# A change to a kernel

A Trainium2 kernel in raw Bass. Each change is traced through the code before it is run; then its result is given, and at the end why.

## The inputs

From the reference program:

~~~python
kernel_name = 'mk_perceiver_d1_seqx_r2_a6c956'
~~~

The reference program's inputs, by name, type and shape:

~~~text
x: float32 [8, 64, 512]
ctx_1024: float32 [8, 1601, 512]
L0_xattn_Wq: float32 [512, 512]
L0_xattn_bq: float32 [512]
L0_xattn_Wk: float32 [512, 512]
L0_xattn_bk: float32 [512]
L0_xattn_Wv: float32 [512, 512]
L0_xattn_bv: float32 [512]
L0_xattn_ln_gamma: float32 [512]
L0_xattn_ln_beta: float32 [512]
L0_attn_q_weight: float32 [512, 16, 32]
L0_attn_v_weight: float32 [512, 16, 32]
L0_attn_out_w: float32 [512, 512]
L0_attn_out_b: float32 [512]
L0_ffn_w_q: float32 [512, 512]
L0_ffn_w_k: float32 [512, 512]
L0_ffn_w_gate: float32 [512, 64]
L0_ffn_value_experts: float32 [8, 8, 512, 64]
L0_ffn_output_experts: float32 [8, 8, 64, 512]
~~~

## The kernel

This version passes the check below. Parts that the changes do not touch are left out, as marked.

~~~python
from contextlib import ExitStack
from math import sqrt
import concourse.bass as bass
from concourse import mybir
F32 = mybir.dt.float32
F32R = mybir.dt.float32r
BF16 = mybir.dt.bfloat16
ALU = mybir.AluOpType
ACT = mybir.ActivationFunctionType
AX_X = mybir.AxisListType.X
P = 128
MASKED = -1e30
LN_EPS = 1e-5
def perceiver_block(nc, a, out):
    B, S, D = a["x"].shape
    T = a["ctx_1024"].shape[1]
    N = B * S
    KC = D // P
    NT = N // P
    ROWS = 4
    CH = T // (P * ROWS)
    REM = T - CH * P * ROWS
    NSLOT = CH * ROWS + 1
# ... lines 24 to 27 left out
    NE = 8
# ... lines 29 to 34 left out
    with ExitStack() as ctx:
        def sb(name, shape, dt=F32):
            return ctx.enter_context(nc.sbuf_tensor(name, shape, dt))
        def sem(name):
            return ctx.enter_context(nc.semaphore(name))
        raw = sb("raw", [P, NSLOT, D])
        hi = sb("hi", [P, NSLOT, D], F32R)
        lo = sb("lo", [P, NSLOT, D], F32R)
# ... lines 43 to 45 left out
        g32 = sb("g32", [P, KC, D])
        mb = sb("mb", [P, KC, D])
        wk = sb("wk", [P, KC, D])
        kv = sb("kv", [P, B, D])
# ... lines 50 to 52 left out
        gh = sb("gh", [P, KC, D], F32R)
        gl = sb("gl", [P, KC, D], F32R)
# ... lines 55 to 64 left out
        cb = sb("cb", [P, KC, P])
# ... lines 66 to 81 left out
        cross = par
        g32f, ghf, glf = (t[:, :, :].rearrange("p k n -> p (k n)") for t in (g32, gh, gl))
        left, right, srow = raw[0:64, 12, :], raw[0:64, 11, :], raw[:, 10, :]
        wv_again = raw[:, 4:8, :]
        wv_raw = sx[:, 4:8, :]
        z = sx[:, 0:4, :]
        tmp = raw[:, 9:11, :]
        wg_raw = raw[:, 8, :].rearrange("p (k n) -> p k n", n=P)
        wg_hi = hi[:, 8, :].rearrange("p (k n) -> p k n", n=P)
        wg_lo = lo[:, 8, :].rearrange("p (k n) -> p k n", n=P)
# ... lines 92 to 96 left out
        gate_rep = [wk, g32]
# ... lines 98 to 101 left out
        gsc = raw[:, 11, :].rearrange("p (r n) -> p r n", r=2)
# ... lines 103 to 106 left out
        gmax = sb("gmax", [P, NT * H2])
        acc = ctx.enter_context(nc.psum_tensor("acc", [P, 3, 512], F32))
        mir = ctx.enter_context(nc.psum_tensor("mir", [P, 3, 512], F32))
        bank = [acc[:, n, :] for n in range(3)] + [mir[:, n, :] for n in range(3)] + [
# ... lines 111 to 116 stand in the diff
        c_mm, c_done, ld_bq = sem("c_mm"), sem("c_done"), sem("ld_bq")
        s_stats, s_aggr, s_var, s_rstd, s_norm = (
            [sem(f"{s}{n}") for n in range(4)] for s in ("s_stats", "s_aggr", "s_var", "s_rstd", "s_norm"))
        xT_mm, xT_hi, xT_lo = sem("xT_mm"), sem("xT_hi"), sem("xT_lo")
        w_hi, w_lo = sem("w_hi"), sem("w_lo")
        q_mm, q_done = sem("q_mm"), sem("q_done")
        ctx_hi, ctx_lo, ctx_sum, sum_out = (sem(s) for s in ("ctx_hi", "ctx_lo", "ctx_sum", "sum_out"))
        gram_mm, cr_act, cr_dve, g_up, mir_mm, g_add, gt_mm, gh_done, gl_done = (
            sem(s) for s in ("gram_mm", "cr_act", "cr_dve", "g_up", "mir_mm", "g_add", "gt_mm", "gh_done", "gl_done"))
        m_mm, m_done, kv_mm, kv_done = (sem(s) for s in ("m_mm", "m_done", "kv_mm", "kv_done"))
        half_ones, s_mm, srow_done, sT_mm, s_done, r_mm, pick_done = (
            sem(s) for s in ("half_ones", "s_mm", "srow_done", "sT_mm", "s_done", "r_mm", "pick_done"))
        bk_near, rk_near, rv_sum, right_near, rb_done, r2_mm, r2_done = (
            sem(s) for s in ("bk_near", "rk_near", "rv_sum", "right_near", "rb_done", "r2_mm", "r2_done"))
        att_mm, y_done, xb_done, z_done, x1_done, ob_done = (
            sem(s) for s in ("att_mm", "y_done", "xb_done", "z_done", "x1_done", "ob_done"))
        qq_done, qq_hi, qq_lo, vv_mm, vv_done, ones_done = (sem(s) for s in ("qq_done", "qq_hi", "qq_lo", "vv_mm", "vv_done", "ones_done"))
        d_mm, d_exp, d_kept, sqb_mm, sqb_done, nv_mm, sv_mm, num_out, sv_rz, rep_mm, sv_done = (
            sem(s) for s in ("d_mm", "d_exp", "d_kept", "sqb_mm", "sqb_done", "nv_mm", "sv_mm", "num_out", "sv_rz", "rep_mm", "sv_done"))
        lg_mm, mx_done, nm_done, e_done, eT_mm, eT_done = (
            sem(s) for s in ("lg_mm", "mx_done", "nm_done", "e_done", "eT_mm", "eT_done"))
        pT_mm, pT_hi, pT_lo, op_mm, x2_done = (sem(s) for s in ("pT_mm", "pT_hi", "pT_lo", "op_mm", "x2_done"))
        k_done, wg_hi_done, wg_lo_done, gl_mm, gT_done, gl2_mm, ge_done, g_step, gm_done = (
            sem(s) for s in ("k_done", "wg_hi_done", "wg_lo_done", "gl_mm", "gT_done", "gl2_mm", "ge_done", "g_step", "gm_done"))
        gmT_mm, gmT_done, gm_stored = (sem(s) for s in ("gmT_mm", "gmT_done", "gm_stored"))
        ld_rep = [sem("ld_rep0"), sem("ld_rep1")]
        ones64_done = sem("ones64_done")
        v_zero, v_mm, v_gated, v_added = (sem(s) for s in ("v_zero", "v_mm", "v_gated", "v_added"))
        den_mm, rden_done, rr_done, num_mm, oT_done = (sem(s) for s in ("den_mm", "rden_done", "rr_done", "num_mm", "oT_done"))
        o_mul, o_hi, o_lo, out_mm, fin, st_out = (sem(s) for s in ("o_mul", "o_hi", "o_lo", "out_mm", "fin", "st_out"))
# ... lines 147 to 165 left out
        def lower(t):
            return t[:, P:16 * P].rearrange("p (m n) -> p m n", m=3)[:, :, 2 * P:4 * P]
# ... lines 168 to 175 left out
        def head_block(t, c, j):
            return t[D1 * j:D1 * j + D1, D1 * c:D1 * c + D1]
        def by_head_of(t):
            return t.rearrange("p (c j d) -> p c j d", j=4, d=D1)
        def spread_heads(t):
            return t[:, 0:P].rearrange("p (c d) -> p c d", d=D1).unsqueeze(2).broadcast_to([P, KC, 4, D1])
        near_heads = headmask[:, :].rearrange("p (j d) -> p j d", d=D1).unsqueeze(1).broadcast_to([P, KC, 4, D1])
        def right_of(b):
            return raw[0:64, 4 + b, :] if b < B - 1 else psum_tmp[0:64, :]
# ... lines 185 to 193 left out
        def near_of(h):
            return kv[:, h % 12, :] if h % 12 < 8 else sx[:, h % 12 - 4, :]
# ... lines 196 to 199 left out
        def three(pe, dst, wh, wl, xh, xl, first, last):
            pe.matmul(dst, wh, xh, start=first, stop=False)
# ... lines 202 to 204 left out
        def _(sp):
            def load_ctx(b, c):
                r, k = chunk(c)
                if c < CH:
                    src = a["ctx_1024"][b, c * P * ROWS:(c + 1) * P * ROWS, :].rearrange("(p r) d -> p r d", r=ROWS)
# ... lines 210 to 216 stand in the diff
            load_ctx(0, 3)
            sp.dma_start(mb[:, :, :], blocks(a["WqT"])).then_inc(ld_wq, 16)
            sp.dma_start(bq[:, :], a["bq"].rearrange("(k p) -> p k", p=P), allow_slow_non_contiguous=True).then_inc(ld_bq, 16)
            sp.dma_start(kv[:, 0:4, :], blocks(a["qw"])).then_inc(ld_qv, 16)
            sp.dma_start(kv[:, 4:8, :], blocks(a["vw"])).then_inc(ld_qv, 16)
            def next_ctx(b, c):
                sp.wait_ge(ctx_sum, b * NADD + (SUMMED[c] - NADD))
                load_ctx(b, c)
            next_ctx(1, 0)
            sp.dma_start(wv_raw, blocks(a["WvT"])).then_inc(ld_wv, 16)
            next_ctx(1, 1)
            sp.dma_start(wk[:, :, :], blocks(a["WkT"])).then_inc(ld_wk, 16)
            next_ctx(1, 2)
            next_ctx(1, 3)
            with sp.Fori(2, B) as b:
                for c in range(CH + 1):
                    next_ctx(b, c)
            sp.wait_ge(ctx_lo, 4 * B)
            sp.wait_ge(ctx_sum, NADD * B)
            sp.dma_start(wv_again, blocks(a["WvT"])).then_inc(ld_wv2, 16)
            sp.dma_start(left[0:32, :], a["bk"].rearrange("(o d) -> o d", o=1).broadcast_to([32, D])).then_inc(ld_bk, 16)
            sp.dma_start(right, a["bv"].rearrange("(o d) -> o d", o=1).broadcast_to([64, D])).then_inc(ld_bv, 16)
            sp.dma_start(raw[:, half(0), :], blocks(a["qw"])).then_inc(ld_w[0], 16)
            sp.wait_ge(mir_mm, B)
            sp.wait_ge(g_add, 5 * B)
            for t, name in ((gamma, "gamma"), (beta, "beta"), (out_b, "out_b")):
                sp.dma_start(t, a[name].rearrange("(o d) -> o d", o=1).broadcast_to([P, D])).then_inc(ld_par, 16)
            sp.wait_ge(kv_mm, B)
            sp.dma_start(raw[:, half(1), :], blocks(a["owT"])).then_inc(ld_w[1], 16)
            sp.wait_ge(wg_hi_done, 1)
            sp.dma_start(wg_raw[:, :, 0:H2 * NE], blocks(a["wg"])).then_inc(ld_wg, 16)
            sp.wait_ge(w_lo, 3)
            sp.dma_start(raw[:, half(0), :], blocks(a["wq2"])).then_inc(ld_w[0], 16)
            sp.wait_ge(w_lo, 4)
            sp.dma_start(raw[:, half(1), :], blocks(a["wk2"])).then_inc(ld_w[1], 16)
            def load_expert(name, e, before):
                sp.wait_ge(w_lo, before)
                sp.dma_start(raw[:, half(e % 2), :], blocks(a[name][e])).then_inc(ld_w[e % 2], 16)
# ... lines 255 to 269 left out
            for e in range(NE):
                load_expert("oe", e, 5 + NE + e)
                if e >= 2:
                    if e == 2:
                        sp.wait_ge(rr_done, 1)
                    else:
                        sp.wait_ge(o_mul, parts(e - 2))
                    load_gates(e)
            outv = out.rearrange("b s d -> (b s) d").rearrange("(i p) d -> p i d", p=P)
            for i in range(NT):
                sp.wait_ge(fin, i + 1)
                sp.dma_start(outv[:, i, :], xres[:, i, :]).then_inc(st_out, 16)
            sp.wait_ge(st_out, 16 * NT)
        @block.gpsimd
        def _(pool):
            pool.memset(ident[:, :], 0.0).then_inc(consts, 1)
            pool.memset(identb[:, :], 0.0).then_inc(consts, 1)
            pool.memset(headmask[:, :], 1.0).then_inc(consts, 1)
            pool.memset(samepos[:, :], 0.0).then_inc(consts, 1)
            pool.memset(causal[:, :], 0.0).then_inc(consts, 1)
            pool.memset(ones[:, :], 1.0).then_inc(consts, 1)
# ... lines 291 to 298 left out
            pool.memset(expo[:, :], -0.5).then_inc(consts, 1)
            pool.memset(neghalf[:, :].bitcast(F32), -0.5).then_inc(consts, 1)
            tie4 = tie[:, :].rearrange("p (g e) -> p g e", e=NE)
            for e in range(NE):
                pool.memset(tie4[:, :, e], float(NE - e)).then_inc(consts, 1)
            pool.wait_ge(consts, 8 + NE)
            for m in (ident, identb):
                pool.affine_select(out=m[:, :], in_=m[:, :], compare_op=ALU.not_equal, fill=1.0, base=0,
                                   pattern=[[-1, P]], channel_multiplier=1).then_inc(consts, 1)
            hm = headmask[:, :].rearrange("p (h d) -> p h d", d=D1)
            pool.affine_select(out=hm, in_=hm, compare_op=ALU.is_ge, fill=0.0, base=0,
                               pattern=[[-D1, 4], [0, D1]], channel_multiplier=1).then_inc(consts, 1)
            pool.wait_ge(consts, 11 + NE)
            pool.affine_select(out=hm, in_=hm, compare_op=ALU.is_ge, fill=0.0, base=D1 - 1,
                               pattern=[[D1, 4], [0, D1]], channel_multiplier=-1).then_inc(consts, 1)
            def rstd_of(n, i):
                pool.wait_ge(s_var[n], i + 1)
                pool.tensor_tensor(rstd[:, i:i + 1], vareps[:, i:i + 1], expo[:, 0:1], ALU.pow).then_inc(s_rstd[n], 1)
            def sums(b, first):
# ... lines 318 to 324 stand in the diff
                    elif not first:
# ... lines 326 to 332 stand in the diff
                                       ALU.add).then_inc(ctx_sum, 1)
                    n += 1
            def masks():
# ... lines 336 to 354 left out
            with pool.Fori(1, B) as b:
# ... lines 356 to 384 left out
                    v = vals[:, i, :, :]
                    pool.tensor_tensor(v, v, tmp[:, i % 2, :].rearrange("p (h k) -> p h k", k=D2), ALU.add).then_inc(v_added, 1)
            with pool.Fori(0, NE) as e:
# ... lines 388 to 395 stand in the diff
                r, k = chunk(c)
                act.wait_ge(ld_ctx[c], b * 16 + 16)
# ... lines 398 to 425 stand in the diff
                               ACT.Copy).then_inc(gh_done, 1)
                act.activation(upper(ghf, 5 * P), upper(g32f, 5 * P), ACT.Copy).then_inc(gh_done, 1)
                act.activation(last_block(ghf), last_block(g32f), ACT.Copy).then_inc(gh_done, 1)
            def m_copy(b, ms=range(KC)):
# ... lines 430 to 456 stand in the diff
            m_copy(B - 2, (0,))
            act.wait_ge(sT_mm, 1)
            act.activation(scol[:, :, :].rearrange("p k (b r) -> p k b r", r=4),
                           bank[7][:, :].rearrange("p (k b r) -> p k b r", k=KC, b=B)[:, :, :, 0:4], ACT.Copy).then_inc(s_done, 1)
            m_copy(B - 2, (1,))
            w_high(W_Q1, 0, 1)
            m_copy(B - 2, (2,))
            def right_part(b):
                act.wait_ge(right_near, 1)
                act.activation(right_of(b), right, ACT.Copy, scale=batch_of[:, b:b + 1]).then_inc(rb_done, 1)
# ... lines 467 to 473 stand in the diff
            def xT_pair_high(n, h):
                for k in range(KC):
                    act.wait_ge(xT_mm, KC + KC * h + k + 1)
                    act.activation(gh[:, k, pair(h)], bank[xT_bank(n, k)][:, pair(h)], ACT.Copy).then_inc(xT_hi, 1)
# ... lines 478 to 482 left out
            for k in range(KC):
                act.wait_ge(q_mm, KC + k + 1)
                act.activation(regroup(qT[:, k, :]), q1_bank(k)[:, :].rearrange("p (t g q) -> p t g q", g=NG, q=16),
                               ACT.Copy).then_inc(q_done, 1)
# ... lines 487 to 489 left out
                act.activation(wvh[:, k, :], xn[:, k, :], ACT.Copy).then_inc(qq_hi, 1)
            act.wait_ge(sqb_mm, 1)
            act.activation(sqb[:, :, :], bank[3][:, 0:NG * H1].rearrange("p (g h) -> p g h", h=H1), ACT.Copy,
                           scale=-INV1).then_inc(sqb_done, 1)
            act.wait_ge(sqb_done, 1)
            def nearness(h):
# ... lines 496 to 498 left out
                for g in range(NG):
                    cols = slice(g * P, (g + 1) * P)
                    act.activation(near_of(h)[:, cols], bank[h % 6][:, cols], ACT.Exp,
                                   bias=sqb[:, g, h:h + 1], scale=2.0 * INV1).then_inc(d_exp, 1)
            def near_high(c):
                act.wait_ge(sv_done, c + 1)
                act.activation(wvh[:, c, :], mb[:, c, :], ACT.Copy).then_inc(pT_hi, 1)
            def near_out(c):
# ... lines 507 to 509 left out
                act.activation(xn[:, c % 2, :], num[:, :], ACT.Copy).then_inc(num_out, 1)
# ... lines 511 to 539 left out
            act.activation(gateT[0:H2 * NE, :], bank[0][0:H2 * NE, :], ACT.Copy).then_inc(gT_done, 1)
            for k in range(KC):
                act.wait_ge(q_mm, 2 * KC + k + 1)
                act.activation(qT[:, k, :], bank[4 + k][:, :], ACT.Copy, scale=SCALE2).then_inc(q_done, 1)
# ... lines 544 to 547 left out
            act.wait_ge(q_mm, 4 * KC)
            w_high(W_VE + 1, 1, 3)
            def expert_high(w, used):
                act.wait_ge(ld_w[w % 2], 16 * (3 + w // 2))
                act.wait_ge(used[0], used[1])
                act.activation(hi[:, half(w % 2), :], raw[:, half(w % 2), :], ACT.Copy).then_inc(w_hi, 1)
            for e in range(NE):
# ... lines 555 to 559 left out
                if e == 0:
                    act.wait_ge(gmT_mm, 1)
                    act.activation(gmT, bank[2][0:H2 * NE, :], ACT.Copy).then_inc(gmT_done, 1)
            def o_high(e, i):
                act.wait_ge(o_mul, NT * e + i + 1)
                act.activation((wvh, gh)[e][:, :, of_tile(i)], o_buf[e][:, :, of_tile(i)], ACT.Copy).then_inc(o_hi, 1)
# ... lines 566 to 572 left out
            for e in range(2, NE):
                expert_high(NE + e, (out_mm, e - 1))
                act.wait_ge(o_mul, parts(e))
                act.activation((wvh, gh)[e % 2][:, :, :], o_buf[e % 2][:, :, :], ACT.Copy).then_inc(o_hi, 1)
        @block.tensor
# ... lines 578 to 589 stand in the diff
                    pe.wait_ge(s_norm[(None, 2, 3)[n]], i + 1)
                    for k in range(KC):
                        mm = pe.transpose(bank[k][:, i * P:(i + 1) * P], xn[:, i, k * P:(k + 1) * P], ident[:, :])
                        if i == NT - 1:
                            mm.then_inc(xT_mm, 1)
            def first_transposes(part):
                if part == 0:
                    pe.wait_ge(consts, 12 + NE)
                else:
                    pe.wait_ge(xT_lo, 2)
                for k in (2 * part, 2 * part + 1):
                    for i in range(NT):
                        pe.wait_ge(s_norm[0], i + 1)
                        mm = pe.transpose(bank[xT_bank(0, k)][:, i * P:(i + 1) * P], xn[:, i, k * P:(k + 1) * P], ident[:, :])
                    mm.then_inc(xT_mm, 1)
# ... lines 605 to 615 stand in the diff
                    mm.then_inc(q_mm, 1)
            def project(wh, wl, banks, n):
                for c in range(KC):
                    for k in range(KC):
                        if c == 0:
                            pe.wait_ge(xT_lo, KC * (n + n // 2) + k + 1)
                        cols = slice(c * P, (c + 1) * P)
                        mm = three(pe, bank[banks + c][:, :], wh[:, k, cols], wl[:, k, cols],
# ... lines 624 to 638 stand in the diff
                        w = hi[0:kk, t, block[0]]
                        pe.matmul(acc[:, 0, 0:3 * P], w, hb[:, 0:3, :], start=start, stop=False, skip_group_check=True)
                        pe.matmul(acc[:, 0, P:3 * P], w, lb[:, 1:3, :], start=False, stop=stop, skip_group_check=True)
                        pe.matmul(mir[:, 2, 0:2 * P], w, lb[:, 0:4:3, :], start=start, stop=stop, skip_group_check=True)
                        w = hi[0:kk, t, block[1]]
                        pe.matmul(acc[:, 1, 0:3 * P], w, hb[:, 1:4, :], start=start, stop=False, skip_group_check=True)
                        pe.matmul(acc[:, 1, P:3 * P], w, lb[:, 2:4, :], start=False, stop=stop, skip_group_check=True)
# ... lines 646 to 652 stand in the diff
                        pe.matmul(acc[:, 2, 2 * P:4 * P], w, hb[:, 0:4:3, :], start=False, stop=stop, skip_group_check=True)
                        mm = pe.matmul(mir[:, 1, :], w, lb, start=start, stop=stop, skip_group_check=True)
                    mm.then_inc(gram_mm, 1)
            def mirror(b):
                pe.wait_ge(cr_act, b * 2 + 2)
                pe.wait_ge(cr_dve, b + 1)
                c2, c3 = cross[:, 0, :], cross[:, 1, :]
                blk = lambda row, n: row[:, n * P:(n + 1) * P]
                c01 = cross[:, 2, :]
                for m, row in enumerate(((blk(c01, 0), blk(c01, 2), blk(c2, 0)),
                                         (blk(c01, 3), blk(c2, 1), blk(c3, 1)),
                                         (blk(c2, 2), blk(c3, 2), blk(c01, 1), blk(c3, 3)))):
                    for n, src in enumerate(row):
                        mm = pe.transpose(mir[:, m, n * P:(n + 1) * P], src, ident[:, :])
                mm.then_inc(mir_mm, 1)
            def g_transposes(b):
                pe.wait_ge(g_add, b * 5 + 5)
                for n, (row, col) in enumerate(((3, 0), (0, 1), (0, 2), (1, 2), (1, 3), (2, 3))):
                    mm = pe.transpose(mir[:, n // 4, (n % 4) * P:(n % 4 + 1) * P], g32[:, row, col * P:(col + 1) * P], ident[:, :])
                mm.then_inc(gt_mm, 1)
            def m_part(b, m, first):
                if first and m == 0:
                    pe.wait_ge(w_lo, 2)
                    pe.wait_ge(q_done, KC)
# ... lines 677 to 684 stand in the diff
                    pe.wait_ge(m_done, b * 4 + m - 1)
                for k in range(KC):
                    rows = slice(m * P, (m + 1) * P)
                    mm = three(pe, bank[6 + m % 2][:, :], gh[:, k, rows], gl[:, k, rows], wvh[:, k, :], wvl[:, k, :],
                               k == 0, k == KC - 1)
                mm.then_inc(m_mm, 1)
            def kv_part(b):
                pe.wait_ge(m_done, b * 4 + 4)
                last = isinstance(b, int) and b == B - 1
                if last:
                    pe.wait_ge(rb_done, B)
                for c in range(KC):
                    for k in range(KC):
                        for j in range(4):
                            cols = slice(c * P + D1 * j, c * P + D1 * j + D1)
                            mm = pe.matmul(head_block(bank[6], c, j), wk[:, k, cols], mb[:, k, cols],
                                           start=(k == 0 and not (last and c)), stop=(k == KC - 1 and not last), skip_group_check=last)
                if last:
                    for c in range(KC):
                        for j in range(4):
                            cols = slice(c * P + D1 * j, c * P + D1 * j + D1)
                            mm = pe.matmul(head_block(bank[6], c, j), left[:, cols], right_of(b)[:, cols],
                                           start=False, stop=True, skip_group_check=True)
                mm.then_inc(kv_mm, 1)
            def kv_of(b, first, halfway, between):
                m_part(b, 0, first)
                m_part(b, 1, first)
                halfway()
                m_part(b, 2, first)
                m_part(b, 3, first)
# ... lines 715 to 725 stand in the diff
                gram(b, False)
                kv_of(b - 1, False, lambda: mirror(b), lambda: g_transposes(b))
            gram(B - 1, False)
            def row_sums():
# ... lines 730 to 742 left out
            def sum_rows():
                pe.wait_ge(g_up, 2 * B)
# ... lines 745 to 750 left out
            def rank2(b):
# ... lines 752 to 757 left out
                for c in range(KC):
                    cols = slice(c * P, (c + 1) * P)
                    mm = pe.matmul(bank[1 + b % 2][:, cols], left[:, cols], right_of(b)[:, cols], start=True, stop=True)
                mm.then_inc(r2_mm, 1)
            def attend(i):
                if i == 0:
                    pe.wait_ge(mir_mm, B)
                    pe.wait_ge(g_add, 5 * B)
# ... lines 766 to 773 left out
                for c in range(KC):
                    for b in (2 * i, 2 * i + 1):
                        cols = slice(c * P, (c + 1) * P)
# ... lines 777 to 807 left out
            def project_1(n):
                for c in range(KC):
                    if n == 0:
                        pe.wait_ge(y_done, (3, 2, 0, 4)[c])
                    for k in range(KC):
                        if c == 0:
                            pe.wait_ge(xT_lo, KC + KC * n + k + 1)
                        cols = slice(c * P, (c + 1) * P)
# ... lines 816 to 951 left out
            def queries_keys(w, c, b):
                for k in range(KC):
                    cols = slice(c * P, (c + 1) * P)
# ... lines 955 to 1031 left out
            def output_products(e):
                pe.wait_ge(w_lo, e + (7 + NE))
                bh, bl = ((wvh, wvl), (gh, gl))[e % 2]
                for i in range(NT):
# ... lines 1036 to 1041 left out
                    elif i == 0:
                        pe.wait_ge(o_lo, parts(e))
                    for k in range(KC):
                        rows = slice(i * P, (i + 1) * P)
                        mm = three(pe, bank[4 + i][:, :], bh[:, k, rows], bl[:, k, rows], hi[:, 4 * (e % 2) + k, :],
                                   lo[:, 4 * (e % 2) + k, :], e == 0 and k == 0, e == NE - 1 and k == KC - 1)
# ... lines 1048 to 1054 left out
        def _(dve):
# ... lines 1056 to 1060 left out
                dve.wait_ge(s_aggr[n], i + 1)
                dve.tensor_scalar(vareps[:, i:i + 1], mv[:, i, 1:2], LN_EPS, None, ALU.add).then_inc(s_var[n], 1)
            def norm_back(n, i):
                src = xn if n == 1 else xres
# ... lines 1065 to 1072 stand in the diff
                dve.wait_ge(q_mm, k + 1)
                dve.tensor_scalar(qT[:, k, :], bank[6 + k % 2][:, :], bq[:, k:k + 1], INV1, ALU.add, ALU.mult).then_inc(q_done, 1)
            def ctx_low(b, c):
                r, k = chunk(c)
                dve.wait_ge(ctx_hi, b * 4 + c + 1)
                dve.tensor_tensor(lo[0:k, r, :], raw[0:k, r, :], hi[0:k, r, :].bitcast(F32), ALU.subtract).then_inc(ctx_lo, 1)
            def cross_copy(b, first):
                dve.wait_ge(gram_mm, b * 4 + 4)
                if not first:
                    dve.wait_ge(mir_mm, b)
                dve.tensor_copy(cross[:, 2, :], mir[:, 2, :]).then_inc(cr_dve, 1)
            def g_sums(b, first):
                dve.wait_ge(g_up, b * 2 + 2)
                dve.wait_ge(cr_act, b * 2 + 2)
                dve.wait_ge(cr_dve, b + 1)
                g = g32f[:, 0:10 * P].rearrange("p (m n) -> p m n", m=2)[:, :, 0:P]
                dve.tensor_tensor(g, g, cross[:, 2, :].rearrange("p (m n) -> p m n", n=P)[:, 0:4:3, :], ALU.add).then_inc(g_add, 1)
                g = g32[:, 2, 2 * P:4 * P]
                dve.tensor_tensor(g, g, cross[:, 0, 2 * P:4 * P], ALU.add).then_inc(g_add, 1)
                g = g32[:, 3, :].rearrange("p (m n) -> p m n", n=P)[:, 0:4:3, :]
                dve.tensor_tensor(g, g, cross[:, 1, :].rearrange("p (m n) -> p m n", n=P)[:, 0:4:3, :], ALU.add).then_inc(g_add, 1)
                dve.wait_ge(g_add, b * 5 + 3)
                dve.wait_ge(mir_mm, b + 1)
                g = upper(g32f, 5 * P)
                dve.tensor_tensor(g, g, mir[:, :, 0:3 * P], ALU.add).then_inc(g_add, 1)
                g = last_block(g32f)
                dve.tensor_tensor(g, g, mir[:, 2, 3 * P:4 * P], ALU.add).then_inc(g_add, 1)
            def gl_low(b):
                dve.wait_ge(gh_done, b * 3 + 1)
                dve.tensor_tensor(lower(glf), mir[:, 0:2, :].rearrange("p m n -> p (m n)")[:, 0:6 * P].rearrange("p (m n) -> p m n", m=3),
                                  lower(ghf).bitcast(F32), ALU.subtract).then_inc(gl_done, 1)
                dve.wait_ge(g_add, b * 5 + 5)
                dve.wait_ge(gh_done, b * 3 + 3)
                dve.tensor_tensor(upper(glf, 5 * P), upper(g32f, 5 * P), upper(ghf, 5 * P).bitcast(F32), ALU.subtract).then_inc(gl_done, 1)
                dve.tensor_tensor(last_block(glf), last_block(g32f), last_block(ghf).bitcast(F32), ALU.subtract).then_inc(gl_done, 1)
            def kv_copy(b):
                dve.wait_ge(kv_mm, b + 1)
                dve.tensor_tensor(by_head_of(kv[:, b, :]), spread_heads(bank[6]), near_heads, ALU.mult).then_inc(kv_done, 1)
# ... lines 1111 to 1150 stand in the diff
                ctx_low(b + 1, 0)
                sum_copy(b)
                g_sums(b, False)
                gl_low(b)
                kv_copy(b - 1)
            for c in range(1, 4):
                ctx_low(B - 1, c)
            def w_low(n, slot):
                dve.wait_ge(w_hi, n + 3)
                dve.tensor_tensor(lo[:, half(slot), :], raw[:, half(slot), :], hi[:, half(slot), :].bitcast(F32),
                                  ALU.subtract).then_inc(w_lo, 1)
            sum_copy(B - 1)
            cross_copy(B - 1, False)
            g_sums(B - 1, False)
            dve.wait_ge(ld_bk, 16)
            top, low = slice(0, 32), slice(32, 64)
            dve.tensor_tensor(by_tile(left[top, :]), by_tile(left[top, :]), near4(top), ALU.mult).then_inc(bk_near, 1)
# ... lines 1168 to 1170 left out
            dve.scalar_tensor_tensor(out=right[top, :], in0=right[top, :], scalar=float(T), in1=bank[0][top, :],
                                     op0=ALU.mult, op1=ALU.add).then_inc(rv_sum, 1)
            dve.tensor_tensor(by_tile(left[low, :]), by_tile(bank[0][low, :]), near4(low), ALU.mult).then_inc(rk_near, 1)
            dve.wait_ge(rv_sum, 1)
            dve.wait_ge(pick_done, 3)
            dve.tensor_tensor(by_tile(right), by_tile(right), near4(slice(0, 64)), ALU.mult).then_inc(right_near, 1)
            gl_low(B - 1)
            kv_copy(B - 2)
            def rank2_add(b):
                dve.wait_ge(r2_mm, b + 1)
                dve.wait_ge(kv_done, b + 1)
                dve.tensor_tensor(kv[:, b, :], kv[:, b, :], bank[1 + b % 2][:, :], ALU.add).then_inc(r2_done, 1)
# ... lines 1183 to 1403 left out
def kernel(x, ctx_1024, L0_xattn_Wq, L0_xattn_bq, L0_xattn_Wk, L0_xattn_bk, L0_xattn_Wv, L0_xattn_bv,
# ... lines 1405 to 1409 left out
    D = x.shape[-1]
# ... lines 1411 to 1432 left out
~~~

## The check

Each version is built for the chip and then run in the instruction-level simulator with its race detector on. The run must end, and the outputs must be finite and agree with the reference within bounds. A version can fail by a data race, a semaphore race, a deadlock, NaN or inf, wrong values, a read of memory that it has not written, or a refusal by the build. The simulator fills memory that was never written with NaN and refuses most reads of bytes that still belong to an earlier tile. The race detector takes semaphore waits and drains, with what follows from them, as order. Queue order serves between TensorE's matmuls and transposes, except in the row-tile case below; on another engine it does not order a compute instruction's write after an earlier compute instruction's read, whatever the distance. It also counts as data races, when nothing orders them, two engines on one PSUM bank and 32-partition quadrant, reads included; two matmuls from different row tiles of one tiling mode into one bank and quadrant; and two Pool instructions in which different Q7 cores both read or both write the same 16 partitions, the cores being counted from each operand's start partition. A wait on an engine's compute instruction covers its earlier compute instructions. Most reads of SBUF or PSUM bytes last written under another tensor's name are refused, padding included.

## Change 1, to the kernel above

~~~diff
--- before.py
+++ after.py
@@ -111,6 +111,8 @@
             ctx.enter_context(nc.psum_tensor(f"bank{n}", [P, 512], F32)) for n in (6, 7)]
         ld_x, ld_qv, ld_wq, ld_wv, ld_wk, ld_par = (sem(s) for s in ("ld_x", "ld_qv", "ld_wq", "ld_wv", "ld_wk", "ld_par"))
         ld_ctx = [sem(f"ld_ctx{c}") for c in range(CH + 1)]
+        ld_first = [sem(f"ld_first{t}") for t in range(ROWS - 1)]
+        first_hi, first_lo = sem("first_hi"), sem("first_lo")
         ld_bk, ld_bv, ld_wv2, ld_wg = (sem(s) for s in ("ld_bk", "ld_bv", "ld_wv2", "ld_wg"))
         ld_w = [sem("ld_w0"), sem("ld_w1")]
         consts, bfconst = sem("consts"), sem("bfconst")
@@ -210,7 +212,9 @@
                 else:
                     src = a["ctx_1024"][b, CH * P * ROWS:T, :].rearrange("p (r d) -> p r d", r=1)
                 sp.dma_start(raw[0:k, r, :], src).then_inc(ld_ctx[c], 16)
-            load_ctx(0, 0)
+            for t in range(ROWS):
+                sp.dma_start(raw[:, t:t + 1, :], a["ctx_1024"][0, 0:P * ROWS, :].rearrange("(p r) d -> p r d", r=ROWS)[:, t:t + 1, :]
+                             ).then_inc(ld_first[t] if t < ROWS - 1 else ld_ctx[0], 16)
             load_ctx(0, 1)
             sp.dma_start(xres[:, :, :], a["x"].rearrange("b s d -> (b s) d").rearrange("(i p) d -> p i d", p=P)).then_inc(ld_x, 16)
             load_ctx(0, 2)
@@ -318,7 +322,11 @@
                 n = 0
                 for t in range(1, NSLOT):
                     c, k = (t // ROWS, P) if t < CH * ROWS else (CH, REM)
-                    if t % ROWS == 0 or t == 1:
+                    if first and t == 1:
+                        pool.wait_ge(ld_first[0], 16)
+                    if first and t < ROWS - 1:
+                        pool.wait_ge(ld_first[t], 16)
+                    elif t % ROWS == 0 or t == 1 or first and t == ROWS - 1:
                         pool.wait_ge(ld_ctx[c], b * 16 + 16)
                     if t > 1:
                         pool.wait_ge(ctx_sum, b * NADD + n)
@@ -326,7 +334,7 @@
                         pool.wait_ge(sum_out, b)
                     if t in SUMMED:
                         pool.wait_ge(ctx_lo, b * 4 + c + 1)
-                    if first and t == ROWS:
+                    if first and t == 2 * ROWS:
                         for i in range(NT):
                             rstd_of(0, i)
                     pool.tensor_tensor(psum_tmp[0:k, :], (raw[:, 0, :] if t == 1 else psum_tmp[0:k, :]), raw[0:k, t, :],
@@ -388,8 +396,8 @@
                 add_values(e)
         @block.scalar
         def _(act):
-            def xT_high(n):
-                for k in range(KC):
+            def xT_high(n, ks=range(KC)):
+                for k in ks:
                     act.wait_ge(xT_mm, KC * (n + n // 2) + k + 1)
                     act.activation(gh[:, k, :], bank[xT_bank(n, k)][:, :], ACT.Copy).then_inc(xT_hi, 1)
             def ctx_high(b, c, first):
@@ -398,28 +406,32 @@
                 if not first:
                     act.wait_ge(gram_mm, b * 4 + c - 3)
                 act.activation(hi[0:k, r, :], raw[0:k, r, :], ACT.Copy).then_inc(ctx_hi, 1)
-            def cross_rows(b, first):
+            def first_high(c, t):
+                if c == 0 and t < ROWS - 1:
+                    act.wait_ge(ld_first[t], 16)
+                else:
+                    act.wait_ge(ld_ctx[c], 16)
+                r = ROWS * c + t
+                act.activation(hi[:, r, :], raw[:, r, :], ACT.Copy).then_inc(first_hi if t < ROWS - 1 else ctx_hi, 1)
+            def cross_rows(b):
                 act.wait_ge(gram_mm, b * 4 + 4)
-                if not first:
-                    act.wait_ge(mir_mm, b)
-                    act.wait_ge(g_add, b * 5)
+                act.wait_ge(mir_mm, b)
+                act.wait_ge(g_add, b * 5)
                 for m in range(2):
                     act.activation(cross[:, m, :], bank[3 + m][:, :], ACT.Copy).then_inc(cr_act, 1)
                 if isinstance(b, int) and b == B - 1:
                     act.wait_ge(s_mm, 1)
                     act.activation(srow, bank[7][:, :], ACT.Copy).then_inc(srow_done, 1)
-                if not first:
-                    act.wait_ge(gh_done, b * 3)
-                    act.wait_ge(gl_done, b * 3)
-                    act.wait_ge(gt_mm, b)
+                act.wait_ge(gh_done, b * 3)
+                act.wait_ge(gl_done, b * 3)
+                act.wait_ge(gt_mm, b)
+                upper_copy()
+            def upper_copy():
                 act.activation(upper(g32f, 5 * P), acc[:, :, 0:3 * P], ACT.Copy).then_inc(g_up, 1)
                 act.activation(last_block(g32f), acc[:, 2, 3 * P:4 * P], ACT.Copy).then_inc(g_up, 1)
-            def gh_high(b, first):
-                if first:
-                    act.wait_ge(q_mm, KC)
-                else:
-                    act.wait_ge(m_mm, b * 4)
-                    act.wait_ge(gl_done, b * 3)
+            def gh_high(b):
+                act.wait_ge(m_mm, b * 4)
+                act.wait_ge(gl_done, b * 3)
                 act.wait_ge(g_add, b * 5 + 5)
                 act.wait_ge(gt_mm, b + 1)
                 act.activation(lower(ghf), mir[:, 0:2, :].rearrange("p m n -> p (m n)")[:, 0:6 * P].rearrange("p (m n) -> p m n", m=3),
@@ -430,27 +442,45 @@
                 for m in ms:
                     act.wait_ge(m_mm, b * 4 + m + 1)
                     act.activation(mb[:, m, :], bank[6 + m % 2][:, :], ACT.Copy).then_inc(m_done, 1)
-            for c in range(4):
-                ctx_high(0, c, True)
+            for c in range(3):
+                for t in range(ROWS):
+                    first_high(c, t)
+            ctx_high(0, 3, True)
             act.wait_ge(ld_wq, 16)
             act.activation(wvh[:, :, :], mb[:, :, :], ACT.Copy).then_inc(w_hi, 1)
-            xT_high(0)
-            cross_rows(0, True)
+            xT_high(0, (0, 1))
+            act.wait_ge(gram_mm, 4)
+            for m in range(2):
+                act.activation(cross[:, m, :], bank[3 + m][:, :], ACT.Copy).then_inc(cr_act, 1)
+            xT_high(0, (2, 3))
+            upper_copy()
             ctx_high(1, 0, False)
+            ctx_high(1, 1, False)
+            act.wait_ge(gt_mm, 1)
+            act.activation(lower(g32f), mir[:, 0:2, :].rearrange("p m n -> p (m n)")[:, 0:6 * P].rearrange("p (m n) -> p m n", m=3),
+                           ACT.Copy).then_inc(gh_done, 1)
+            ctx_high(1, 2, False)
             act.wait_ge(ld_wv, 16)
             act.wait_ge(q_mm, KC)
             act.activation(wvh[:, :, :], wv_raw, ACT.Copy).then_inc(w_hi, 1)
-            gh_high(0, True)
-            with act.Fori(1, B - 1) as b:
+            act.wait_ge(gh_done, 1)
+            act.wait_ge(g_add, 5)
+            act.activation(gh[:, :, :], g32[:, :, :], ACT.Copy).then_inc(gh_done, 2)
+            ctx_high(1, 3, False)
+            cross_rows(1)
+            ctx_high(2, 0, False)
+            m_copy(0)
+            gh_high(1)
+            with act.Fori(2, B - 1) as b:
                 for c in range(1, 4):
                     ctx_high(b, c, False)
-                cross_rows(b, False)
+                cross_rows(b)
                 ctx_high(b + 1, 0, False)
                 m_copy(b - 1)
-                gh_high(b, False)
+                gh_high(b)
             for c in range(1, 4):
                 ctx_high(B - 1, c, False)
-            cross_rows(B - 1, False)
+            cross_rows(B - 1)
             def w_high(n, slot, count):
                 act.wait_ge(ld_w[slot], 16 * count)
                 act.activation(hi[:, half(slot), :], raw[:, half(slot), :], ACT.Copy).then_inc(w_hi, 1)
@@ -467,7 +497,7 @@
             for b in range(4):
                 right_part(b)
             m_copy(B - 2, (3,))
-            gh_high(B - 1, False)
+            gh_high(B - 1)
             for b in range(4, B):
                 right_part(b)
             m_copy(B - 1)
@@ -578,12 +608,12 @@
         def _(pe):
             def value_query_products():
                 pe.wait_ge(ld_qv, 32)
-                pe.wait_ge(q_done, KC)
+                pe.wait_ge(g_up, 2)
                 for c in range(KC):
                     for k in range(KC):
                         for j in range(4):
                             cols = slice(c * P + D1 * j, c * P + D1 * j + D1)
-                            mm = pe.matmul(head_block(bank[7], c, j), kv[:, k, cols], kv[:, 4 + k, cols], start=(k == 0), stop=(k == KC - 1))
+                            mm = pe.matmul(head_block(bank[0], c, j), kv[:, k, cols], kv[:, 4 + k, cols], start=(k == 0), stop=(k == KC - 1))
                 mm.then_inc(c_mm, 1)
             def transposes(n):
                 for i in range(NT):
@@ -605,11 +635,12 @@
             def first_queries(part):
                 if part == 0:
                     pe.wait_ge(w_lo, 1)
-                    pe.wait_ge(xT_lo, KC)
                 for c in (2 * part, 2 * part + 1):
                     if part:
                         pe.wait_ge(q_done, c - 1)
                     for k in range(KC):
+                        if c == 0:
+                            pe.wait_ge(xT_lo, k + 1)
                         cols = slice(c * P, (c + 1) * P)
                         mm = three(pe, bank[6 + c % 2][:, :], wvh[:, k, cols], wvl[:, k, cols], gh[:, k, :], gl[:, k, :],
                                    k == 0, k == KC - 1)
@@ -624,15 +655,24 @@
                                    gh[:, k, :], gl[:, k, :], k == 0, k == KC - 1)
                     mm.then_inc(q_mm, 1)
             def gram(b, first):
+                second = isinstance(b, int) and b == 1
                 for c in range(CH + 1):
-                    if first and c >= 2:
-                        first_transposes(c - 2)
+                    if first and c == CH:
+                        first_transposes(0)
                     r, kk = chunk(c)
-                    pe.wait_ge(ctx_lo, b * 4 + c + 1)
+                    if not first or c == CH:
+                        pe.wait_ge(ctx_lo, b * 4 + c + 1)
                     for t in range(r.start, r.stop):
+                        if first and c < CH:
+                            if t < r.stop - 1:
+                                pe.wait_ge(first_lo, (ROWS - 1) * c + t - r.start + 1)
+                            else:
+                                pe.wait_ge(ctx_lo, c + 1)
                         start, stop = t == 0, t == NSLOT - 1
                         if start and not first:
                             pe.wait_ge(g_add, b * 5)
+                        if start and second:
+                            pe.wait_ge(c_done, 1)
                         block = [slice(m * P, (m + 1) * P) for m in range(KC)]
                         hb = hi[0:kk, t, :].rearrange("p (j n) -> p j n", n=P)
                         lb = lo[0:kk, t, :].rearrange("p (j n) -> p j n", n=P)
@@ -646,7 +686,9 @@
                         pe.matmul(mir[:, 2, 2 * P:4 * P], w, lb[:, 0:2, :], start=False, stop=stop, skip_group_check=True)
                         w = hi[0:kk, t, block[2]]
                         pe.matmul(acc[:, 2, 0:2 * P], w, hb[:, 2:4, :], start=start, stop=stop, skip_group_check=True)
-                        if start and not first:
+                        if start and second:
+                            pe.wait_ge(gh_done, 1)
+                        elif start and not first:
                             pe.wait_ge(gl_done, b * 3 - 2)
                         pe.matmul(mir[:, 0, :], w, lb, start=start, stop=stop, skip_group_check=True)
                         w = hi[0:kk, t, block[3]]
@@ -677,8 +719,6 @@
                     pe.wait_ge(ld_wk, 16)
                 if m == 0:
                     pe.wait_ge(gl_done, b * 3 + 3)
-                if first and m == 1:
-                    pe.wait_ge(c_done, 1)
                 if not first and m == 0:
                     pe.wait_ge(kv_done, b)
                 if not (first and m < 2):
@@ -715,11 +755,12 @@
                 between()
                 kv_part(b)
             gram(0, True)
+            first_transposes(1)
+            mirror(0)
             first_queries(0)
-            mirror(0)
+            g_transposes(0)
+            value_query_products()
             first_queries(1)
-            value_query_products()
-            g_transposes(0)
             gram(1, False)
             kv_of(0, True, lambda: mirror(1), lambda: g_transposes(1))
             with pe.Fori(2, B - 1) as b:
@@ -1065,8 +1106,8 @@
                 dve.wait_ge(s_rstd[n], i + 1)
                 dve.tensor_scalar(xn[:, i, :], src[:, i, :], mv[:, i, 0:1], rstd[:, i:i + 1],
                                   ALU.subtract, ALU.mult).then_inc(s_norm[n], 1)
-            def xT_low(n):
-                for k in range(KC):
+            def xT_low(n, ks=range(KC)):
+                for k in ks:
                     dve.wait_ge(xT_hi, KC * (n + n // 2) + k + 1)
                     dve.tensor_tensor(gl[:, k, :], bank[xT_bank(n, k)][:, :], gh[:, k, :].bitcast(F32), ALU.subtract).then_inc(xT_lo, 1)
             def query_copy(k):
@@ -1111,40 +1152,60 @@
             def sum_copy(b):
                 dve.wait_ge(ctx_sum, b * NADD + NADD)
                 dve.tensor_scalar(sx[:, b, :], psum_tmp[:, :], 1.0, None, ALU.mult).then_inc(sum_out, 1)
-            ctx_low(0, 0)
-            ctx_low(0, 1)
+            def first_low(c, t):
+                if t < ROWS - 1:
+                    dve.wait_ge(first_hi, (ROWS - 1) * c + t + 1)
+                else:
+                    dve.wait_ge(ctx_hi, c + 1)
+                r = ROWS * c + t
+                dve.tensor_tensor(lo[:, r, :], raw[:, r, :], hi[:, r, :].bitcast(F32), ALU.subtract
+                                  ).then_inc(first_lo if t < ROWS - 1 else ctx_lo, 1)
+            for c in range(2):
+                for t in range(ROWS):
+                    first_low(c, t)
             dve.wait_ge(ld_x, 16)
             for i in range(NT):
                 norm_front(0, i)
             for i in range(NT):
+                first_low(2, i)
                 norm_back(0, i)
-            ctx_low(0, 2)
             ctx_low(0, 3)
             dve.wait_ge(w_hi, 1)
             dve.tensor_tensor(wvl[:, :, :], mb[:, :, :], wvh[:, :, :].bitcast(F32), ALU.subtract).then_inc(w_lo, 1)
-            xT_low(0)
+            xT_low(0, (0, 1))
             cross_copy(0, True)
+            xT_low(0, (2, 3))
+            sum_copy(0)
+            g_sums(0, True)
             dve.wait_ge(ld_bq, 16)
             query_copy(0)
+            ctx_low(1, 0)
             query_copy(1)
-            ctx_low(1, 0)
-            g_sums(0, True)
+            dve.wait_ge(c_mm, 1)
+            dve.wait_ge(consts, 12 + NE)
+            dve.tensor_tensor(by_head_of(cb[:, :, :].rearrange("p k n -> p (k n)")), spread_heads(bank[0]), near_heads,
+                              ALU.mult).then_inc(c_done, 1)
+            ctx_low(1, 1)
             query_copy(2)
             query_copy(3)
+            ctx_low(1, 2)
             dve.wait_ge(w_hi, 2)
             dve.tensor_tensor(wvl[:, :, :], wv_raw, wvh[:, :, :].bitcast(F32), ALU.subtract).then_inc(w_lo, 1)
-            sum_copy(0)
-            gl_low(0)
-            dve.wait_ge(c_mm, 1)
-            dve.wait_ge(consts, 12 + NE)
-            dve.tensor_tensor(by_head_of(cb[:, :, :].rearrange("p k n -> p (k n)")), spread_heads(bank[7]), near_heads,
-                              ALU.mult).then_inc(c_done, 1)
+            dve.wait_ge(gh_done, 3)
+            dve.tensor_tensor(gl[:, :, :], g32[:, :, :], gh[:, :, :].bitcast(F32), ALU.subtract).then_inc(gl_done, 3)
+            ctx_low(1, 3)
             sub = ident[0:64, 0:64]
             dve.tensor_reduce(hm4[:, :], sub.rearrange("p (n j) -> p j n", j=4), AX_X, ALU.add).then_inc(pick_done, 1)
             dve.tensor_reduce(which[:, :], sub.rearrange("p (n j) -> p n j", j=4), AX_X, ALU.add).then_inc(pick_done, 1)
             dve.wait_ge(pick_done, 2)
             dve.tensor_tensor(batch_of[:, :], which[:, 0:B], which[:, B:2 * B], ALU.add).then_inc(pick_done, 1)
-            with dve.Fori(1, B - 1) as b:
+            cross_copy(1, False)
+            ctx_low(2, 0)
+            sum_copy(1)
+            g_sums(1, False)
+            gl_low(1)
+            kv_copy(0)
+            with dve.Fori(2, B - 1) as b:
                 for c in range(1, 4):
                     ctx_low(b, c)
                 cross_copy(b, False)
~~~

### Trace

1. The hunks in order.
- Semaphores: `ld_first[0..2]`, `first_hi` and `first_lo` are added.
- SP: the load of raw slots 0..3 becomes four DMAs, and only the last one increments `ld_ctx[0]`.
- Pool `sums`: the first batch waits per slot, and `rstd_of` moves from t = 4 to t = 8.
- ACT: `xT_high` takes `ks`. `first_high` is added, and `cross_rows` and `gh_high` lose `first`. The prologue is rewritten, and batch 1 is peeled.
- PE `value_query_products`: it writes bank[0] instead of bank[7] and waits on `g_up`.
- PE `first_queries`: `xT_lo, KC` becomes `xT_lo, k + 1`.
- PE `gram`: waits per slot, with `c_done` and `gh_done` gates for batch 1.
- PE `m_part`: its `c_done` wait goes. The prologue order changes.
- DVE: `xT_low` takes `ks`. `first_low` is added, the order changes, and batch 1 is peeled.

2. Split load. The uses of `SUMMED` and `chunk` imply CH = 3, NSLOT = 13 and slots 4c..4c+3 per chunk. Pool at t = 1 waits `ld_first[0]` and `ld_first[1]`, at t = 2 `ld_first[2]`, at t = 3 `ld_ctx[0]` 16. ACT waits the same way per slot. Slots 0, 1, 2 and 3 are each covered before a read. The reload `next_ctx(1, 0)` waits on `ctx_sum`. If the omitted `SUMMED` marks the last slot of each chunk (3, 7, 11, 12), as its use as a count suggests, that sum waited `ctx_lo` 1, which follows all four `first_low(0, t)`. Closed on that reading.

3. Does moving `rstd_of` to t = 8 deadlock? DVE reaches `norm_front` after `first_low(1, 3)`, where `ctx_lo` is 2. Pool at t = 7 needs `ctx_lo` 2, which is present, and at t = 8 it emits the four rstd values. DVE then alternates `first_low(2, i)` with `norm_back(0, i)`, and its last `first_low` makes `ctx_lo` 3, which Pool wants only at t = 11. The definition of `SUMMED` is left out, so this close keeps the reading of step 2.

4. `first_hi` and `first_lo` counts. ACT increments `first_hi` three times per chunk, so DVE for (c, t) = (2, 2) waits 3·2+2+1 = 9, the ninth. PE at slot 10 waits `first_lo` 3·2+10−8+1 = 9. Slot 11 waits `ctx_lo` 3, and chunk 3 waits 4. These agree.

5. Prologue progress. PE runs chunks 0..2, then `first_transposes(0)` on `s_norm[0]`, then chunk 3 on `ctx_lo` 4, then `first_transposes(1)` on `xT_lo` 2. DVE gives `ctx_lo` 4, then `wvl`, then `xT_low(0, (0, 1))`. ACT gives `xT_hi` 1 and 2 before it waits for `gram_mm` 4. Nothing circles.

6. Which banks do the first transposes use? The definition of `xT_bank` is left out. In the earlier order both parts ran inside `gram(0, True)`, before chunks 2 and 3. Every `gram` slot writes acc 0, 1, 2 and mir 0, 1, 2, which are banks 0..5 and hold open sums across all chunks. A start=True transpose into one of them would destroy its sums, so a passing kernel leaves banks 6 and 7. A [P, 512] fp32 block fills a bank, and k = 0, 1 must coexist, as must k = 2, 3, since no wait lies inside a pair. Hence each pair occupies banks 6 and 7, and `pe.wait_ge(xT_lo, 2)` in part 1 guards that reuse.

7. Next writer of bank 6. PE order is now `first_transposes(1)`, `mirror(0)`, `first_queries(0)`. For c = 0, k = 0 the waits are `w_lo` 1 and `pe.wait_ge(xT_lo, k + 1)` = 1. Then `three(pe, bank[6 + c % 2][:, :], ...)` writes bank[6] with start at k == 0. `xT_lo` is already 2, so this wait adds nothing. Bank 6 now holds one block of the pair k = 2, 3. Its readers are ACT `xT_high(0, (2, 3))` and DVE `xT_low(0, (2, 3))`. The latter raises `xT_lo` to 3 and 4, awaited only at k = 2 and k = 3, after the overwrite.

8. Does another wait close it? `mirror(0)` waits `cr_act` 2 and `cr_dve` 1. ACT issues both cross copies before `xT_high(0, (2, 3))`, and DVE issues `cross_copy(0, True)` before `xT_low(0, (2, 3))`. `w_lo` 1 comes from the `wvl` subtraction, earlier still. None of them covers the reads of bank 6. The removed `xT_lo, KC` wait was the one that covered all four. The matmul write is therefore unordered against an ACT read and a DVE read of the same bytes and bank. The Trainium skill's PSUM page also makes a TensorE write beside a read in one bank and quadrant a collision. This holds whichever of k = 2, 3 sits in bank 6.

9. Could the first queries block instead? Their k = 2 matmul waits for `xT_lo` 3, and ACT and DVE still reach it, because those reads need no later PE work. No deadlock hides the race.

10. Remaining places. `value_query_products` writes bank[0] after `g_up` 2, when both ACT reads of acc are done. The last DVE readers in `g_sums` use cross and mir, not acc. `gram(1, False)` starts acc 0 after `c_done` 1, so bank 0 is closed.

11. The peeled g path. `gh_done` counts 1 for the lower copy into `g32f` and 2 for the full copy into `gh`. DVE waits 3 and adds 3 to `gl_done`. `gh_high(1)` and `gl_low(1)` then use 4..6, and these agree. The lower copy follows `gt_mm` 1, and `gram(1)` writes mir 0 and 1 after `gh_done` 1. The full `gh` copy follows `q_mm` KC, so the query operands are free.

12. Batch 1 progress. `first_queries(1)` needs `q_done` 1 and 2 from `query_copy(0)` and `query_copy(1)`. `c_mm` comes from PE before `first_queries(1)`, and DVE waits for it after `query_copy(1)`, whose `q_mm` 2 is from part 0. `m_copy(0)` precedes `gh_high(1)` on ACT, which waits `m_mm` 4. No cycle appears.

13. Weighing. The counts and the peeling close. The relaxed wait in `first_queries(0)` leaves bank[6] open to PE while ACT and DVE must still read transposed x from it. The missing order exists on every schedule and comes early. Wrong queries could follow, but the detector meets the unordered accesses first. The forecast is a data race on PSUM bank 6.

Verdict before the run: it fails with a data race (chance of passing: 4 in 100).

### Result

The version failed with a data race.

~~~text
PsumBankConflict: PSUM bank conflict (core 0): PE WRITE(bank6) and the earlier Activation READ(bank6) both use PSUM bank 6, partitions 0-31, and nothing orders them: the earlier instruction is Activation instruction #19 and engine PE is only synchronized with Activation instructions through #18.
Prior Instruction I-528 : ACT Activation wait:S[xT_mm]>=3 out=[dt.float32r@gh_set+1024:[[2048, 128], [1, 512]]] in=[dt.float32@bank6_set:[[512, 128], [1, 512]], 0, 1, 0] func=ActivationFunctionType.Copy  update:S[xT_hi]++1
Current Instruction I-1216 :  PE Matmult wait:S[xT_lo]>=1 out=[dt.float32@bank6_set:[[512, 128], [1, 512]]] in=[dt.float32r@gh_set:[[2048, 128], [1, 512]], dt.float32r@wvh_set:[[2048, 128], [1, 128]]] start_tensor_calc=True stop_tensor_calc=False tile_size=(128, 128) tile_position=(0, 0) 
~~~

## Trying a fix

Steps 7 and 8 found this. The read on `xT_mm` 3 is `xT_high` for k = 2 in bank 6; the PE matmul waiting on `xT_lo` 1 overwrites it. Part 0 must wait for `xT_lo` 3, which follows both reads. Bank 7's first query write already follows `xT_lo` 4.

~~~diff
--- before.py
+++ after.py
@@ -636,4 +636,5 @@
                 if part == 0:
                     pe.wait_ge(w_lo, 1)
+                    pe.wait_ge(xT_lo, KC - 1)
                 for c in (2 * part, 2 * part + 1):
                     if part:
~~~

`xT_lo` 3 follows the DVE subtraction for k = 2, which itself waited for the ACT copy, so bank 6 is free of readers. The k = 3 wait precedes every write of bank 7. ACT and DVE reach those reads after `first_transposes(1)` and need no later PE work, so no deadlock should arise. The main risk is a hidden second fault in the peeled first batches, whose printed counts and bank handovers otherwise agree. Chance of passing: 88 in 100.

The patched version passed the check.

The run confirms that `pe.wait_ge(xT_lo, KC - 1)` gives the missing order and that no second fault stopped the check; the patched version was not run on a chip. It cures the fault, and gives up only the early start of the k = 0 and k = 1 matmuls. "The k = 3 wait precedes every write of bank 7" is too wide: it precedes the query writes, while `first_transposes` wrote there earlier.

## Why change 1 failed

The deciding rule, in the message and in the Trainium skill's PSUM page, is that two engines on one bank and quadrant need order. By that page the chip does not arbitrate: it raises an error and readers mostly get wrong data, so a chip is exposed too. Before the change, the one wait for all four blocks protected both banks as well as the operands.

The trace in hindsight. The forecast was right. Steps 7 and 8 decided it: the relaxed wait, and `cr_act` 2 reaching only as far as the cross copies. Steps 2 and 3 rested on a reading of `SUMMED`, which is left out. Step 6 inferred the banks because `xT_bank` is left out; the message settles that k = 2 is in bank 6. Its words "no wait lies inside a pair" overlook the `s_norm[0]` waits in the loop; these order no reader of a bank, so its inference stands. The patched version keeps the split loads, the moved `rstd_of`, the bank 0 products and the peeled batch 1, so the check found no fault in the places that steps 2 to 5 and 9 to 12 examined.

To carry over. When a wait for a whole set is relaxed to one per block, check whether it also guarded the destination bank: the first write must be ordered after the last read out of that bank, and not only after the instruction that makes its own operand ready.
